# A change to a kernel

A Trainium2 kernel in raw Bass. Each change is traced through the code before it is run; then its result is given, and at the end why.

## The inputs

From the reference program:

~~~python
kernel_name = 'mk_flamingo_gated_d1_seqx_r2_8cf811'
~~~

The reference program's inputs, by name, type and shape:

~~~text
x: float32 [2, 2048, 512]
ctx_1024: float32 [2, 77, 512]
mask_BxS_ff1: float32 [2, 2048]
mask_BxS2_ik0: int32 [2, 77]
g_xattn: float32 [1]
g_ffn: float32 [1]
L0_xattn_Ws: float32 [512, 512]
L0_xattn_W: float32 [512, 512]
L0_xattn_w: float32 [512, 1]
L0_xattn_b: float32 [1, 512]
L0_xattn_Wcw: float32 [1, 512]
L0_xattn_bcw: float32 [1]
L0_xattn_Wcb: float32 [1, 512]
L0_xattn_bcb: float32 [1]
L0_ffn_clip_x: float32 [1]
L0_ffn_clip_down: float32 [1]
L0_ffn_w_gate: float32 [1408, 512]
L0_ffn_w_up: float32 [1408, 512]
L0_ffn_w_down: float32 [512, 1408]
~~~

## The kernel

This version passes the check below. Parts that the changes do not touch are left out, as marked.

~~~python
import concourse.bass as bass
from concourse import mybir
from contextlib import ExitStack
def flamingo_gated_block(nc, x, ctx_in, q_mask, g_xattn, g_ffn, Ws, W, w, b, Wcw, bcw, Wcb, bcb,
                         clip_x, clip_down, w_gate, w_up, w_down, out, h_spill):
    f32 = mybir.dt.float32
    bf16 = mybir.dt.bfloat16
    i32 = mybir.dt.int32
    i16 = mybir.dt.int16
    ALU = mybir.AluOpType
    ACT = mybir.ActivationFunctionType
    AX = mybir.AxisListType.X
    B, S, D = x.shape
    T = ctx_in.shape[1]
    I = w_gate.shape[0]
    P = 128
    TILES = B * S // P
    BT = S // P
    EC = D // P
# ... lines 20 to 24 left out
    NEG = -1e30
    PAD = -3e38
    EPS = 1e-5
    QMAX = 127.0
    MAGIC = 12582912.0
    XSLOT = 7
    STAGE = EC * T
    PIECES = 3 * STAGE
    PER_B, LAST = STAGE, 2 * STAGE
    WIDTH = (S, S - 512, 512)
    SLOT, NSLOT = 3 * S, 3
    UNITS = []
    for stage, sizes in enumerate(([3] * (STAGE // 3) + [STAGE % 3], [4] * (STAGE // 4), [12] * (STAGE // 12) + [4] * 2)):
        for n in sizes:
# ... lines 39 to 45 stand in the diff
    GB = -(-T // JT)
    assert S == Q4 * 512 and B == 2 and D == Q4 * P and T <= 32 * KG
    x_rows = x.rearrange("b s d -> (b s) d")
    out_rows = out.rearrange("b s d -> (b s) d")
    x_tiles = x_rows.rearrange("(t p) d -> p t d", p=P)
    stack = ExitStack()
    with stack:
        def sb(name, shape, dt=f32):
            return stack.enter_context(nc.sbuf_tensor(name, shape, dt))
        def sem(name):
            return stack.enter_context(nc.semaphore(name))
# ... lines 57 to 60 left out
        ring = big[:, 0:R0]
        F0 = R0 + EC * S
        xnT = big[:, R0:F0].rearrange("p (k c) -> p k c", k=EC)
        Z0 = F0 + 2 * S
        feat = big[:, F0:Z0].rearrange("p (s c) -> p s c", s=2)
# ... lines 66 to 68 left out
        ws_sb = big[:, Z0:Z0 + EC * D].rearrange("p (k e) -> p k e", k=EC)
# ... lines 70 to 77 left out
        def x_first(i):
            return early[:, i * D:(i + 1) * D] if i < FIT else late[:, (i - FIT) * D:(i - FIT + 1) * D]
        aux = sb("aux", [P, 7680])
        w_sb = aux[:, 0:2048].rearrange("p (k e) -> p k e", k=EC)
# ... lines 82 to 84 left out
        txtT = aux[:, 4096:4096 + EC * B * T].rearrange("p (k n) -> p k n", k=EC)
        wcb_bc = aux[:, 4736:4736 + 2 * EC * P].rearrange("p (c k m) -> p c k m", c=2, k=EC)
# ... lines 87 to 101 left out
        atxt = sb("atxt", [P, EC, B * T])
# ... lines 103 to 105 left out
        mask_last = sb("mask_last", [P, 1], i32)
        neg_last = sb("neg_last", [P, 1])
        rows16 = sb("rows16", [4 * EC, P])
        cols16 = sb("cols16", [P, 4, EC])
        wcol, bcol, cwcol = cols16[:, 0, :], cols16[:, 1, :], cols16[:, 2:4, :]
        scal = sb("scal", [P, 6])
        tg = sb("tg", [P, 2])
        sig = sb("sig", [P, 2])
        silu_warm = sb("silu_warm", [P, 2])
        maski = sb("maski", [P, KG, B], i32)
        negm = sb("negm", [P, KG, B])
        bn = sb("bn", [P, TILES, 6])
        mean = sb("mean", [P, TILES])
        var = sb("var", [P, TILES])
        rstd = sb("rstd", [P, TILES])
        ta = sb("ta", [P, TILES])
        tb = sb("tb", [P, TILES])
        mxn = sb("mxn", [P, TILES])
        mstd = sb("mstd", [P, TILES])
        smx = sb("smx", [P, Q4, Q4])
        block_sums = sb("block_sums", [P, 3, Q4])
        soft = sb("soft", [P, 3, TILES])
        num, den = soft[:, 0:2, :], soft[:, 2, :]
# ... lines 129 to 136 stand in the diff
        sgux = sb("sgux", [P, IC, 2])
        sd = sb("sd", [P, EC])
        hm = sb("hm", [P, RB * IC])
        ps = stack.enter_context(nc.psum_tensor("ps", [P, 8 * 512], f32))
        def bank(k):
            return ps[:, k * 512:(k + 1) * 512]
        def bankb(k):
            return bank(k).bitcast(bf16)
        LB = 7
        TB, FB, WB, AB, SOFTB = (3, 4), (5, 6), (7, 4), (2, 7, 7, 7), (3, 4, 3, 4)
        y_ready = sem("y_ready")
        out_stored = [sem(f"out_stored{k}") for k in range(3)]
        x_in = [sem(f"x_in{k}") for k in range(BT // 2)]
        xs_in = [sem(f"xs_in{k}") for k in range(4)]
        w_in = [sem(f"w_in{k}") for k in range(2)]
        ws_in = [sem(f"ws_in{k}") for k in range(2)]
        text_in = sem("text_in")
# ... lines 154 to 159 stand in the diff
        h_ready = sem("h_ready")
        h_stored = [sem(f"h_stored{k}") for k in range(SPILLED)]
        x1_ready = sem("x1_ready")
        scol_scaled = sem("scol_scaled")
        hq_ready = sem("hq_ready")
# ... lines 165 to 168 left out
        cols_ready = sem("cols_ready")
# ... lines 170 to 173 left out
        mask_in = sem("mask_in")
# ... lines 175 to 177 left out
        xn_transposed = sem("xn_transposed")
        projected = sem("projected")
        xnT_ready = sem("xnT_ready")
        feat_ready = sem("feat_ready")
        max_ready = sem("max_ready")
        sums_ready = sem("sums_ready")
        tanh_done = sem("tanh_done")
        shifted = sem("shifted")
        exp_done = sem("exp_done")
        soft_done = sem("soft_done")
# ... lines 188 to 200 left out
        wc_spread = sem("wc_spread")
        txt_transposed = sem("txt_transposed")
        txt_copied = sem("txt_copied")
        txt_projected = sem("txt_projected")
        atxt_ready = sem("atxt_ready")
# ... lines 206 to 210 left out
        soft_step = sem("soft_step")
# ... lines 212 to 214 left out
        mstd_step = sem("mstd_step")
# ... lines 216 to 228 left out
        def place(p):
            first, n, width = UNITS[UNIT_OF[p]]
            col = UNIT_OF[p] % NSLOT * SLOT + (p - first) * width
            return slice(col, col + width)
        def free_at(p):
            u = UNIT_OF[p]
            if u < NSLOT:
                return 0
            first, _, width = UNITS[u]
            before, n, old = UNITS[u - NSLOT]
            return before + min(n, -(-(p + 1 - first) * width // old))
# ... lines 240 to 248 stand in the diff
        FEATS, FEAT_AT = [], {}
        for ph in range(B * EC):
            turns = {3: (-17, -9, 2, 10), 5: (20, 30, 40, 50)}.get(ph, (10, 20, 30, 40))
            for part in range(Q4 if ph < EC + 2 else Q4 - 1):
                if ph:
                    for k in range(EC):
                        FEAT_AT[(ph - 1) * T + turns[part] + 2 * k] = len(FEATS), k
                FEATS.append((ph // EC, ph % EC, part, ph % 2, part * 512))
        for k in range(2):
            for i in range(EC):
                FEAT_AT[(B * EC - 1) * T + 10 + 12 * k + 2 * i] = len(FEATS), i
# ... lines 260 to 267 left out
        JOBS = [("gu", i) for i in range(IC)] + [("d", i) for i in range(EC)]
# ... lines 269 to 282 left out
        ROWQ = (Q4, Q4 - 1)
        MSTD_AT, SD_AT = 520, 530
        def store_out(sp, n):
            rb, j = order2[n // 4], n % 4
            sp.wait_ge(y_ready, n + 1)
            sp.dma_start(out_rows[(4 * rb + j) * P:(4 * rb + j + 1) * P, :], y[:, n % 3, :])\
              .then_inc(out_stored[n % 3], 16)
        @block.sync
        def _(sp):
# ... lines 292 to 298 stand in the diff
            def x_again(n):
                i = n % BT
                sp.dma_start(xs[:, i % 4, :], x_rows[(BT + i) * P:(BT + i + 1) * P, :]).then_inc(xs_in[i % 4], 16)
            def weight_in(job):
                kind, row = JOBS[job]
                if kind == "d":
                    sp.dma_start(wstage[:, :], w_down[row * P:(row + 1) * P, :]).then_inc(wt_in, 16)
                else:
                    sp.dma_start(wstage[:, 0:D], w_gate[row * P:(row + 1) * P, :]).then_inc(wt_in, 16)
                    sp.dma_start(wstage[:, D:2 * D], w_up[row * P:(row + 1) * P, :]).then_inc(wt_in, 16)
            for n in range(4):
                x_again(n)
            sp.wait_ge(crow_projected, 1)
            sp.wait_ge(txt_projected, EC)
            weight_in(0)
            for p in range(PIECES):
                if p in STATS_AT:
                    i = STATS_AT[p]
                    sp.wait_ge(stats_ready, BT + i + 1)
                    x_again(i + 4)
                if p in MAX1_AT and MAX1_AT[p] + 4 < BT:
                    i = MAX1_AT[p]
                    sp.wait_ge(max_ready, i + 1)
                    sp.wait_ge(xn_transposed, BT + i + 1)
                    x_again(i + 4)
                if p in QUANT_AT and QUANT_AT[p][1] == 3 and QUANT_AT[p][0] + 1 < NJOB:
                    sp.wait_ge(wq_ready, QUANT_AT[p][0] + 1)
                    weight_in(QUANT_AT[p][0] + 1)
            sp.wait_ge(max_ready, BT)
            sp.wait_ge(xn_transposed, TILES)
# ... lines 329 to 350 left out
            for n in range(TILES):
# ... lines 352 to 358 left out
                if q >= 1 and k < SPILLED and j % 2 == 0:
# ... lines 360 to 363 left out
                    sp.dma_start(h_slots[:, slot2[k], cut, :], h_spill[k][:, cut, :]).then_inc(h_loaded[k], 16)
            for n in range(TILES - 2, TILES):
                store_out(sp, n)
            for s in range(3):
                sp.wait_ge(out_stored[s], 16 * len(range(s, TILES, 3)))
        @block.gpsimd
        def _(pool):
# ... lines 371 to 378 left out
            pool.wait_ge(cols_ready, 1)
            nc.gpsimd.tensor_copy(wslide[:, :, 31:32], wcol.unsqueeze(2)).then_inc(wslide_ready, 1)
            for c, src in enumerate((g_xattn, g_ffn, clip_x, clip_down, bcw, bcb)):
                pool.dma_start(scal[:, c:c + 1], src.partition_broadcast(P)).then_inc(scal_in, 16)
            for part in range(Q4):
                for k in range(KG):
                    n = min(32, T - 32 * k)
                    pool.dma_start(maski[32 * part:32 * part + n, k, :], q_mask[:, 32 * k:32 * k + n].rearrange("b g -> g b"),
                                   allow_slow_non_contiguous=True).then_inc(mask_in, 16)
            for j in range(JT):
                n = len(range(j, T, JT))
                pool.dma_start(mask_last[32 * j:32 * j + n, :], q_mask[1:2, j::JT].rearrange("b g -> g b"),
                               allow_slow_non_contiguous=True).then_inc(mask_in, 16)
        @block.scalar
        def _(act):
            act.dma_start(rows16[0:EC, :], w.rearrange("(k p) o -> k (p o)", p=P)).then_inc(cols_in, 16)
# ... lines 395 to 403 stand in the diff
                                     ACT.Identity).then_inc(xnT_ready, 1)
            def copy_feat_first(part):
# ... lines 406 to 428 stand in the diff
            def exp_scores(bt, c):
                act.wait_ge(shifted, Q4 * bt + c + 1)
                es = e_sb[:, c, 0:ROWQ[bt] * KG * 32]
                nc.scalar.activation(es, es, ACT.Exp).then_inc(exp_done, 1)
            for u in range(UNIT_OF[EARLY], len(UNITS)):
                first, n, width = UNITS[u]
                at = u % NSLOT * SLOT
                unit = ring[:, at:at + n * width]
                act.wait_ge(sums_ready, first + n - EARLY)
                nc.scalar.activation(unit, unit, ACT.Tanh).then_inc(tanh_done, 1)
                if u in EXP_AFTER:
                    exp_scores(*EXP_AFTER[u])
            act.wait_ge(shifted, Q4 * B + 1)
            nc.scalar.activation(e_last, e_last, ACT.Exp).then_inc(exp_done, 1)
            act.wait_ge(soft_done, 1)
            for c in range(2):
                last = nc.scalar.activation(gate_ws[:, c, :], num[:, c, :], ACT.Tanh, bias=scal[:, 4 + c:5 + c])
            last.then_inc(ws_ready, 1)
            act.wait_ge(gates_ready, 1)
            nc.scalar.activation(silu_warm[:, :], tg[:, :], ACT.Silu)
            act.wait_ge(alpha_ready, 1)
            def scale_x(n):
# ... lines 451 to 453 left out
                nc.scalar.activation(xu[:, n % 2, :], xt[:, n % 3, :], ACT.Identity, bias=beta[:, n:n + 1],
                                     scale=alpha[:, n:n + 1]).then_inc(xu_ready, 1)
# ... lines 456 to 483 left out
            def scale_h(q, j):
                if q >= SLOTS and j == 0:
                    act.wait_ge(h_loaded[q - SLOTS], 16 * NC)
                part = h_slots[:, slot2[q], :, j * P:(j + 1) * P]
                nc.scalar.activation(h_int[:, slot2[q], :, j, 0:P], part, ACT.Copy, scale=gmax[:, 3:4]).then_inc(hu_ready, 1)
            def residual(n):
# ... lines 490 to 494 left out
                nc.scalar.activation(x1[:, n % 4, :], xres[n % XSLOT], ACT.Identity, bias=resB[:, g:g + 1],
                                     scale=resA[:, g:g + 1]).then_inc(x1_ready, 1)
# ... lines 497 to 504 left out
        def _(dve):
            steps = [0]
            def link(ins):
                steps[0] += 1
                ins.then_inc(dve_step, 1)
                dve.wait_ge(dve_step, steps[0])
            v = nc.vector
            def move(dst, src):
                return v.tensor_scalar(dst, src, 1.0, None, ALU.mult)
            def chained(lead, ops):
                for k, op in enumerate(ops):
                    if lead + k:
# ... lines 517 to 541 stand in the diff
                dve.wait_ge(stats_ready, first + n)
                chained(STAT * turn, mean_rstd_ops(slice(first, first + n)))
            def normalise(buf, i, turn):
                dve.wait_ge(dve_chain, STAT * (turn + 1))
                v.tensor_scalar(buf, buf, mean[:, i:i + 1], rstd[:, i:i + 1], ALU.subtract, ALU.mult)\
# ... lines 547 to 550 left out
            v.memset(negm[:, :, :], PAD)
            v.memset(neg_last[:, :], PAD)
            dve.wait_ge(cols_transposed, 1)
            v.tensor_copy(cols16[:, :, :], bank(7)[:, 0:4 * EC].rearrange("p (c k) -> p c k", c=4))\
             .then_inc(cols_ready, 1)
            def first_stats(g0, g1, turn):
                for g in range(g0, g1):
                    dve.wait_ge(x_in[g], 32)
                    for i in (2 * g, 2 * g + 1):
                        stats_of(x_first(i), i)
                block_stats(2 * g0, 2 * (g1 - g0), turn)
                for i in range(2 * g0, 2 * g1):
                    normalise(x_first(i), i, turn)
            def text_bias(e):
                dve.wait_ge(txt_projected, e + 1)
# ... lines 566 to 589 stand in the diff
                if p < PER_B:
                    src, bt = feat[:, e % 2, :], 0
                elif p < LAST:
                    src, bt = feat[:, e % 2, 0:S - 512], 1
                else:
                    home, col = LAST_FEAT[e]
                    src, bt = feat[:, home, col:col + 512], 1
                if free_at(p):
                    dve.wait_ge(scored, free_at(p))
                v.tensor_scalar(ring[:, place(p)], src, atxt[:, e, bt * T + t:bt * T + t + 1], None,
                                ALU.add).then_inc(sums_ready, 1)
            def copy_xnT(i):
                dve.wait_ge(xn_transposed, BT + i + 1)
                dve.wait_ge(projected, Q4 * EC)
                v.tensor_copy(xnT[:, :, i * P:(i + 1) * P], bank(TB[i % 2]).rearrange("p (k c) -> p k c", k=EC))\
                 .then_inc(xnT_ready, 1)
            def copy_feat(n):
                _, _, _, home, col = FEATS[n]
                dve.wait_ge(projected, n + 1)
                move(feat[:, home, col:col + 512], bank(FB[n % 2])).then_inc(feat_ready, 1)
            def soft_rho(bt):
                dve.wait_ge(scored, PER_B * (bt + 1))
                for k in range(KG):
                    v.tensor_scalar(rho_sb[:, k, :], bank(k), negm[:, k, bt:bt + 1], None, ALU.add).then_inc(rho_copied, 1)
# ... lines 614 to 658 left out
            def quantise_weights(job, step):
# ... lines 660 to 662 left out
                part = width // parts
# ... lines 664 to 668 left out
                elif step == 1:
                    dve.wait_ge(wt_step, lead + 1)
                    v.tensor_scalar(wsc[:, 0:parts], wsc[:, 0:parts], 1.0 / QMAX, None, ALU.mult).then_inc(wt_step, 1)
                    dve.wait_ge(wt_step, lead + 2)
                    v.reciprocal(wsc[:, 2:2 + parts], wsc[:, 0:parts]).then_inc(wt_step, 1)
                elif step == 2:
                    dve.wait_ge(wt_step, lead + 3)
                    for c in range(parts):
                        row_part = wstage[:, c * part:(c + 1) * part]
                        last = v.tensor_scalar(row_part, row_part, wsc[:, 2 + c:3 + c], MAGIC, ALU.mult, ALU.add)
                    last.then_inc(wt_step, 1)
                else:
# ... lines 681 to 683 left out
                    v.tensor_scalar(wq_sb[:, 0:width], whole, MAGIC, QMAX, ALU.subtract, ALU.min).then_inc(wq_ready, 1)
                    if kind == "d":
                        move(sd[:, row:row + 1], wsc[:, 0:1])
                    else:
                        move(sgu[:, row, :], wsc[:, 0:2])
            def copy_weights(job):
                kind, row = JOBS[job]
                cols = slice(row * P, (row + 1) * P)
                dve.wait_ge(wq_transposed, job + 1)
                if kind == "d":
                    move(wd[:, 0:8, cols], bankb(WB[0]).rearrange("p (j c) -> p j c", j=8))
                    move(wd[:, 8:IC, cols], bankb(WB[1])[:, 0:(IC - 8) * P]
                         .rearrange("p (j c) -> p j c", j=IC - 8)).then_inc(wq_copied, 1)
# ... lines 697 to 702 stand in the diff
                    dve.wait_ge(crow_projected, 1)
                    v.tensor_copy(crow[:, :, :, 0:T], bank(TB[0])[:, 0:2 * B * T].rearrange("p (c b t) -> p c b t", c=2, b=B))\
                     .then_inc(crow_ready, 1)
                if p == later(CROW_AT) + 1:
                    dve.wait_ge(crow_ready, 1)
                    v.tensor_copy(crow_last[:, :, :, :], crow[:, :, 1, 0:JT * GB].rearrange("p n (g j) -> p n j g", j=JT))
                if p in MAX0_AT:
                    i = MAX0_AT[p]
                    row_max(x_first(i), i)
                if p in STATS_AT:
                    i = STATS_AT[p]
                    dve.wait_ge(xs_in[i % 4], 16 * (i // 4 + 1))
                    stats_of(xs[:, i % 4, :], BT + i)
# ... lines 716 to 722 stand in the diff
                    i = NORM_AT[p]
                    dve.wait_ge(xs_in[i % 4], 16 * (BT // 4 + i // 4 + 1))
                    normalise(xs[:, i % 4, :], BT + i, 3)
                if p in MAX1_AT:
                    i = MAX1_AT[p]
                    row_max(xs[:, i % 4, :], BT + i).then_inc(max_ready, 1)
                if p in FEAT_COPY_AT:
                    if FEATS[FEAT_COPY_AT[p]][2] == 0 and p > T:
                        dve.wait_ge(sums_ready, T * (p // T) - EARLY)
# ... lines 732 to 735 left out
                    quantise_weights(*QUANT_AT[p])
                if p in RHO_AT:
                    soft_rho(RHO_AT[p])
                if p in SHIFT_AT:
                    soft_shift(*SHIFT_AT[p])
# ... lines 741 to 754 stand in the diff
                if p == later(SD_AT + 1):
                    dve.wait_ge(sd_transposed, 1)
                    v.tensor_copy(scol, bank(TB[0])).then_inc(scol_ready, 1)
                if p % T == 0:
                    dve.wait_ge(feat_ready, feats_before(p))
                    dve.wait_ge(atxt_ready, min(p // T, EC - 1) + 1)
                if p == EARLY:
# ... lines 762 to 785 stand in the diff
                scaled = v.reciprocal(gmax[:, 3:4], gmax[:, 2:3])
                if c:
                    scaled.then_inc(hscale_ready, 1)
# ... lines 789 to 796 stand in the diff
                if n >= 2:
                    dve.wait_ge(xq_transposed, n - 1)
                v.tensor_scalar(xq[:, n % 2, :], xu[:, n % 2, :], -QMAX - 1.0, QMAX, ALU.max, ALU.min)\
# ... lines 800 to 808 stand in the diff
                    if rb + 1 < RB and i in (1, 3, 5, 7):
                        quantise_x(4 * (rb + 1) + i // 2)
                    dve.wait_ge(silu_done, m + 1)
                    dve.wait_ge(up_done, m + 1)
# ... lines 813 to 816 left out
                    v.scalar_tensor_tensor(h_slots[:, rb % SLOTS, i, :], bank(3 + m % 3), sgux[:, i, 1:2],
                                           sg[:, m % 2, :], ALU.mult, ALU.mult).then_inc(h_ready, 1)
# ... lines 819 to 824 left out
            v.tensor_scalar(scol, scol, gmax[:, 2:3], tg[:, 1:2], ALU.mult, ALU.mult).then_inc(scol_scaled, 1)
            def clip_h(q, j):
                rows = slice(j * P, (j + 1) * P)
# ... lines 828 to 835 left out
            for q in range(RB):
                for j in range(4):
# ... lines 838 to 846 left out
                    v.tensor_tensor(y[:, n % 3, :], y[:, n % 3, :], x1[:, n % 4, :], ALU.add).then_inc(y_ready, 1)
        @block.tensor
        def _(pe):
            mm = nc.tensor.matmul
            def transpose_rows(buf, i):
                pe.wait_ge(xn_ready, i + 1)
                if i >= 2:
                    pe.wait_ge(xnT_ready, i - 1)
                for k in range(EC):
                    last = nc.tensor.transpose(bank(TB[i % 2])[:, k * P:(k + 1) * P], buf[:, k * P:(k + 1) * P], ident[:, :])
                last.then_inc(xn_transposed, 1)
            def project(n, steps=range(EC)):
                bt, e, part, _, _ = FEATS[n]
                if 0 in steps:
                    pe.wait_ge(xnT_ready, BT * bt + 4 * (part + 1))
                    if n >= 2:
                        pe.wait_ge(feat_ready, n - 1)
                for k in steps:
                    last = mm(bank(FB[n % 2]), w_sb[:, k, e * P:(e + 1) * P], xnT[:, k, part * 512:(part + 1) * 512],
                              start=(k == 0), stop=(k == EC - 1), skip_group_check=True)
                if EC - 1 in steps:
                    last.then_inc(projected, 1)
            def project_text(e):
                for k in range(EC):
                    last = mm(bank(AB[e])[:, 0:B * T], ws_sb[:, k, e * P:(e + 1) * P],
                              txtT[:, k, :], start=(k == 0), stop=(k == EC - 1))
                last.then_inc(txt_projected, 1)
            def keep_warm(n):
                for _ in range(n):
                    mm(bank(WB[0])[:, 0:P], identb[:, :], identb[:, :], start=True, stop=True)
            pe.wait_ge(consts_ready, 1)
# ... lines 878 to 883 stand in the diff
                    col = (k % 2) * B * T + bt * T
# ... lines 885 to 906 stand in the diff
                e, t = p // T % EC, p % T
                unit = ring[:, place(p)]
                if p == UNITS[UNIT_OF[p]][0]:
                    pe.wait_ge(tanh_done, UNIT_OF[p] + 1)
                if p < LAST:
                    k, g = t // 32, t % 32
                    for part in range(Q4 if p < PER_B else Q4 - 1):
                        last = mm(bank(k)[32 * part:32 * part + 32, :], wslide[:, e, 31 - g:63 - g],
                                  unit[:, part * 512:(part + 1) * 512], start=(e == 0 and g == 0), stop=True,
                                  skip_group_check=True)
                else:
                    j, g = t % JT, t // JT
                    last = mm(bank(LB)[32 * j:32 * j + 32, :], wslide[:, e, 31 - g:63 - g], unit,
                              start=(e == 0 and g == 0), stop=True, skip_group_check=True)
                last.then_inc(scored, 1)
            def transpose_last():
                pe.wait_ge(rho_copied, 2 * KG + 1)
                for c in range(Q4):
                    last = nc.tensor.transpose(bank(SOFTB[0])[:, c * P:(c + 1) * P], rho_sb[:, 0, c * P:(c + 1) * P],
                                               ident[:, :])
                last.then_inc(rho_transposed, 1)
            def transpose_scores(bt, c):
                if c >= 2:
                    pe.wait_ge(shifted, Q4 * bt + c - 1)
                for k in range(KG):
                    last = nc.tensor.transpose(bank(SOFTB[c])[:, k * P:(k + 1) * P], rho_sb[:, k, c * P:(c + 1) * P],
                                               ident[:, :])
                last.then_inc(rho_transposed, 1)
            def transpose_weights(job, half):
                kind, _ = JOBS[job]
                if half == 0:
# ... lines 938 to 940 left out
                    else:
                        pe.wait_ge(atxt_ready, EC)
# ... lines 943 to 946 left out
                for bk, col, src in chunks[4:] if half else chunks[:4]:
                    last = nc.tensor.transpose(bankb(WB[bk])[:, col:col + P], wq_sb[:, src:src + P], identb[:, :])
                if half:
                    last.then_inc(wq_transposed, 1)
            for p in range(PIECES):
                if p in TEXT_AT:
                    pe.wait_ge(ws_in[1], 16)
                    pe.wait_ge(atxt_ready, TEXT_AT[p])
                    project_text(TEXT_AT[p])
                if p == CROW_AT:
                    pe.wait_ge(wc_spread, 1)
                    pe.wait_ge(w_in[1], 16)
                    pe.wait_ge(xnT_ready, BT)
                    for c in range(2):
                        for k in range(EC):
                            last = mm(bank(TB[0])[:, c * B * T:(c + 1) * B * T], wcb_bc[:, c, k, :], txtT[:, k, :],
                                      start=(k == 0), stop=(k == EC - 1))
                    last.then_inc(crow_projected, 1)
                if p in NORM_AT:
                    if NORM_AT[p] == 0:
                        pe.wait_ge(crow_ready, 1)
# ... lines 968 to 973 stand in the diff
                if p == SD_AT + 1:
                    pe.wait_ge(sd_spread, 1)
                    for j in range(EC):
                        last = nc.tensor.transpose(bank(TB[0])[:, j * P:(j + 1) * P], sd_bc[:, j, :], ident[:, :])
                    last.then_inc(sd_transposed, 1)
                if p == PER_B:
                    pe.wait_ge(rho_copied, KG)
# ... lines 981 to 983 left out
                if p in TSCORE_AT:
                    bt, c = TSCORE_AT[p]
                    if c == 0:
                        pe.wait_ge(rho_copied, KG * (bt + 1))
                        pe.wait_ge(feat_ready, feats_before(p))
                    transpose_scores(bt, c)
                score(p)
            pe.wait_ge(shifted, Q4 * B)
            transpose_last()
# ... lines 993 to 999 stand in the diff
                if n >= 2:
                    pe.wait_ge(xqT_ready, n - 1)
                for k in range(EC):
                    last = nc.tensor.transpose(bankb(6 + n % 2)[:, k * P:(k + 1) * P],
                                               xq[:, n % 2, k * P:(k + 1) * P], identb[:, :])
                last.then_inc(xq_transposed, 1)
            pe.wait_ge(alpha_ready, 1)
            pe.wait_ge(wq_copied, IC + EC)
            def first_rows(t):
                pe.wait_ge(xqT_ready, t + 1)
                cols = slice(t * P, (t + 1) * P)
                for i in range(FIRST_STEPS):
                    for g in range(2):
                        for k in range(EC):
                            last = mm(bank(3 * g + i)[:, cols], wgu8[:, 2 * k + g, i * P:(i + 1) * P],
                                      xqT[:, 0, k, cols], start=(k == 0), stop=(k == EC - 1))
                        if t == BTL - 1:
                            last.then_inc(up_done if g else gate_done, 1)
# ... lines 1018 to 1023 left out
            for rb in range(RB):
                pe.wait_ge(xqT_ready, 4 * (rb + 1))
                for i in range(FIRST_STEPS if rb == 0 else 0, IC):
                    m = rb * IC + i
                    for g in range(2):
                        if m >= 3:
                            pe.wait_ge(silu_done if g == 0 else h_ready, m - 2)
                        for k in range(EC):
                            last = mm(bank(3 * g + m % 3), wgu8[:, 2 * k + g, i * P:(i + 1) * P],
# ... lines 1033 to 1042 left out
            for q in range(RB):
                for j in range(4):
# ... lines 1045 to 1048 left out
                    for i in range(IC):
                        last = mm(bank(n % 6), hq[:, q % 2, i, j * P:(j + 1) * P], wd[:, i, :],
# ... lines 1051 to 1073 left out
~~~

## The check

Each version is built for the chip and then run in the instruction-level simulator with its race detector on. The run must end, and the outputs must be finite and agree with the reference within bounds. A version can fail by a data race, a semaphore race, a deadlock, NaN or inf, wrong values, a read of memory that it has not written, or a refusal by the build. The simulator fills memory that was never written with NaN and refuses most reads of bytes that still belong to an earlier tile.

## Change 1, to the kernel above

~~~diff
--- before.py
+++ after.py
@@ -39,7 +39,7 @@
             UNITS.append((sum(u[1] for u in UNITS), n, WIDTH[stage]))
     assert sum(u[1] for u in UNITS) == PIECES
     UNIT_OF = [u for u, (_, n, _) in enumerate(UNITS) for _ in range(n)]
-    EARLY = 6
+    EARLY = 9
     KG = -(-T // 32)
     Q4 = 4
     JT = 4
@@ -129,8 +129,9 @@
         gate_ws = sb("gate_ws", [P, 2, TILES])
         resA = sb("resA", [P, TILES])
         resB = sb("resB", [P, TILES])
-        alpha = sb("alpha", [P, TILES])
-        beta = sb("beta", [P, TILES])
+        ab = sb("ab", [P, 2, TILES])
+        alpha, beta = ab[:, 0, :], ab[:, 1, :]
+        tgr = sb("tgr", [P, TILES])
         gmax = sb("gmax", [P, 4])
         wsc = sb("wsc", [P, 4])
         sgu = sb("sgu", [P, IC, 2])
@@ -154,6 +155,7 @@
         wq_ready = sem("wq_ready")
         wt_in = sem("wt_in")
         alpha_ready = sem("alpha_ready")
+        late_sums = sem("late_sums")
         sgux_ready = sem("sgux_ready")
         xu_ready = sem("xu_ready")
         xt_in = [sem(f"xt_in{k}") for k in range(3)]
@@ -240,9 +242,9 @@
         MAX0_AT = {12 + 4 * i: i for i in range(BT)}
         TEXT_AT = {2 + 12 * (e - 1): e for e in range(1, EC)}
         BIAS_AT = {later(at): e for at, e in TEXT_AT.items()}
-        CROW_AT = 8
+        SPREAD_AT, CROW_AT, MASK_AT = 18, 30, 82
         STATS_AT = {84 + 4 * i: i for i in range(BT)}
-        CHAIN_AT = {148 + 2 * k: k for k in range(3)}
+        CHAIN_AT = {148 + 2 * k: k for k in range(2)}
         NORM_AT = {164 + 6 * i: i for i in range(BT)}
         MAX1_AT = {at + 2: i for at, i in NORM_AT.items()}
         COPY_AT = {later(at): i for at, i in NORM_AT.items()}
@@ -292,7 +294,11 @@
             def x_pair(g):
                 for i in (2 * g, 2 * g + 1):
                     sp.dma_start(x_first(i), x_rows[i * P:(i + 1) * P, :]).then_inc(x_in[g], 16)
-            for g in range(BT // 2):
+            x_pair(0)
+            x_pair(1)
+            sp.dma_start(w_sb[:, :, 0:P], W.rearrange("(k p) e -> p k e", p=P)[:, :, 0:P]).then_inc(w_in[0], 16)
+            sp.dma_start(ws_sb[:, :, 0:P], Ws.rearrange("(k p) e -> p k e", p=P)[:, :, 0:P]).then_inc(ws_in[0], 16)
+            for g in range(2, BT // 2):
                 x_pair(g)
             sp.dma_start(ws_sb[:, :, P:D], Ws.rearrange("(k p) e -> p k e", p=P)[:, :, P:D]).then_inc(ws_in[1], 16)
             sp.dma_start(w_sb[:, :, P:D], W.rearrange("(k p) e -> p k e", p=P)[:, :, P:D]).then_inc(w_in[1], 16)
@@ -395,9 +401,8 @@
             for c, src in enumerate((b, Wcw, Wcb)):
                 act.dma_start(rows16[EC * (c + 1):EC * (c + 2), :], src.rearrange("o (k p) -> (o k) p", p=P))\
                    .then_inc(cols_in, 16)
+            act.wait_ge(x_in[0], 32)
             act.dma_start(txt, ctx_in.rearrange("b t d -> t b d")).then_inc(text_in, 16)
-            act.dma_start(w_sb[:, :, 0:P], W.rearrange("(k p) e -> p k e", p=P)[:, :, 0:P]).then_inc(w_in[0], 16)
-            act.dma_start(ws_sb[:, :, 0:P], Ws.rearrange("(k p) e -> p k e", p=P)[:, :, 0:P]).then_inc(ws_in[0], 16)
             def copy_first(i):
                 act.wait_ge(xn_transposed, i + 1)
                 nc.scalar.activation(xnT[:, :, i * P:(i + 1) * P], bank(TB[i % 2]).rearrange("p (k c) -> p k c", k=EC),
@@ -406,23 +411,39 @@
                 act.wait_ge(projected, part + 1)
                 nc.scalar.activation(feat[:, 0, part * 512:(part + 1) * 512], bank(FB[part % 2]), ACT.Identity)\
                   .then_inc(feat_ready, 1)
-            def early_tanh(part):
+            def early_tanh(part, t0, t1):
                 act.wait_ge(feat_ready, part + 1)
                 act.wait_ge(atxt_ready, 1)
                 cols = slice(part * 512, (part + 1) * 512)
-                for t in range(EARLY):
+                for t in range(t0, t1):
                     last = nc.scalar.activation(ring[:, t * S + part * 512:t * S + part * 512 + 512], feat[:, 0, cols], ACT.Tanh, bias=atxt[:, 0, t:t + 1])
                     if part == Q4 - 1 and t % 3 == 2:
                         last.then_inc(tanh_done, 1)
             for i in range(4):
                 copy_first(i)
+            act.wait_ge(txt_transposed, 1)
+            for h in range(2):
+                last = nc.scalar.activation(txtT[:, 2 * h:2 * h + 2, :],
+                                            bank(h)[:, 0:2 * B * T].rearrange("p (k n) -> p k n", k=2), ACT.Identity)
+            last.then_inc(txt_copied, 1)
             copy_feat_first(0)
-            for part in range(1, Q4):
-                for i in range(4 * part, 4 * part + 4):
-                    copy_first(i)
-                early_tanh(part - 1)
-                copy_feat_first(part)
-            early_tanh(Q4 - 1)
+            act.wait_ge(txt_projected, 1)
+            nc.scalar.activation(atxt[:, 0, :], bank(AB[0])[:, 0:B * T], ACT.Identity, bias=bcol[:, 0:1])\
+              .then_inc(atxt_ready, 1)
+            for i in range(4, 8):
+                copy_first(i)
+            early_tanh(0, 0, 6)
+            copy_feat_first(1)
+            early_tanh(1, 0, 6)
+            for i in range(8, 12):
+                copy_first(i)
+            early_tanh(0, 6, EARLY)
+            early_tanh(1, 6, EARLY)
+            early_tanh(2, 0, 6)
+            early_tanh(3, 0, 6)
+            act.wait_ge(late_sums, 3)
+            rest = ring[:, 6 * S:9 * S].rearrange("p (t r) -> p t r", t=3)[:, :, 1024:S]
+            nc.scalar.activation(rest, rest, ACT.Tanh).then_inc(tanh_done, 1)
             act.wait_ge(scal_in, 96)
             nc.scalar.activation(tg[:, :], scal[:, 0:2], ACT.Tanh)
             nc.scalar.activation(sig[:, :], scal[:, 2:4], ACT.Exp, scale=-1.0).then_inc(gates_ready, 1)
@@ -517,25 +538,26 @@
                         dve.wait_ge(dve_chain, lead + k)
                     ins = op()
                     ins.then_inc(dve_chain, 1)
-            def rsqrt_ops(o, a, tmp):
-                ops = [lambda: v.tensor_scalar(tmp.bitcast(i32), a.bitcast(i32), 1, None, ALU.logical_shift_right),
-                       lambda: v.tensor_scalar(o.bitcast(i32), tmp.bitcast(i32), -1.0, float(0x5f3759df),
-                                               ALU.mult, ALU.add)]
-                for _ in range(3):
-                    ops += [lambda: v.tensor_tensor(tmp, o, o, ALU.mult),
-                            lambda: v.scalar_tensor_tensor(tmp, tmp, -0.5, a, ALU.mult, ALU.mult),
-                            lambda: v.scalar_tensor_tensor(o, tmp, 1.5, o, ALU.add, ALU.mult)]
-                return ops
+            def rsqrt_ops(o, a, t, q):
+                return [lambda: v.tensor_scalar(o.bitcast(i32), a.bitcast(i32), -0.5, float(0x5f3759df),
+                                                ALU.mult, ALU.add),
+                        lambda: v.tensor_tensor(t, o, o, ALU.mult),
+                        lambda: v.tensor_tensor(t, t, a, ALU.mult),
+                        lambda: v.scalar_tensor_tensor(q, t, -10.0 / 3.0, t, ALU.add, ALU.mult),
+                        lambda: v.scalar_tensor_tensor(o, q, 5.0, o, ALU.add, ALU.mult),
+                        lambda: v.tensor_tensor(t, o, o, ALU.mult),
+                        lambda: v.scalar_tensor_tensor(t, t, -0.5 * 0.375 ** 3, a, ALU.mult, ALU.mult),
+                        lambda: v.scalar_tensor_tensor(o, t, 1.5 * 0.375, o, ALU.add, ALU.mult)]
             def mean_rstd_ops(s):
-                st, mn, vr, rs, a, c = bn[:, s, :], mean[:, s], var[:, s], rstd[:, s], ta[:, s], tb[:, s]
+                st, mn, rs = bn[:, s, :], mean[:, s], rstd[:, s]
+                a, c, q = ta[:, s], tb[:, s], var[:, s]
                 return [lambda: v.tensor_tensor(mn, st[:, :, 1], st[:, :, 4], ALU.add),
                         lambda: v.tensor_scalar(mn, mn, 0.5, None, ALU.mult),
                         lambda: v.tensor_tensor(a, st[:, :, 1], st[:, :, 4], ALU.subtract),
                         lambda: v.scalar_tensor_tensor(a, a, 0.25, a, ALU.mult, ALU.mult),
-                        lambda: v.tensor_tensor(c, st[:, :, 2], st[:, :, 5], ALU.add),
-                        lambda: v.scalar_tensor_tensor(vr, c, 1.0 / D, a, ALU.mult, ALU.add),
-                        lambda: v.tensor_scalar(c, vr, EPS, None, ALU.add)] + rsqrt_ops(rs, c, a)
-            STAT = 7 + 2 + 3 * 3
+                        lambda: v.scalar_tensor_tensor(c, st[:, :, 2], D * EPS, st[:, :, 5], ALU.add, ALU.add),
+                        lambda: v.scalar_tensor_tensor(c, c, 1.0 / D, a, ALU.mult, ALU.add)] + rsqrt_ops(rs, c, a, q)
+            STAT = 6 + 8
             def stats_of(src, i):
                 v.bn_stats(bn[:, i, :], src).then_inc(stats_ready, 1)
             def block_stats(first, n, turn):
@@ -566,24 +588,32 @@
                 v.tensor_scalar(atxt[:, e, :], bank(AB[e])[:, 0:B * T],
                                 bcol[:, e:e + 1], None, ALU.add).then_inc(atxt_ready, 1)
             first_stats(0, 2, 0)
-            dve.wait_ge(txt_transposed, 1)
-            v.tensor_copy(txtT[:, 0:2, :], bank(0)[:, 0:2 * B * T].rearrange("p (k n) -> p k n", k=2))
-            v.tensor_copy(txtT[:, 2:4, :], bank(1)[:, 0:2 * B * T].rearrange("p (k n) -> p k n", k=2))\
-             .then_inc(txt_copied, 1)
             first_stats(2, 4, 1)
-            text_bias(0)
             first_stats(4, BT // 2, 2)
-            dve.wait_ge(cols_ready, 1)
-            v.tensor_copy(wcb_bc, cwcol.unsqueeze(3).to_broadcast([P, 2, EC, P])).then_inc(wc_spread, 1)
-            dve.wait_ge(mask_in, 16 * (Q4 * KG + JT))
-            full = T // 32
-            v.tensor_scalar(negm[:, 0:full, :], maski[:, 0:full, :], -NEG, NEG, ALU.mult, ALU.add)
-            for part in range(Q4):
-                rows = slice(32 * part, 32 * part + T - 32 * full)
-                v.tensor_scalar(negm[rows, full:KG, :], maski[rows, full:KG, :], -NEG, NEG, ALU.mult, ALU.add)
-            for j in range(JT):
-                rows = slice(32 * j, 32 * j + len(range(j, T, JT)))
-                v.tensor_scalar(neg_last[rows, :], mask_last[rows, :], -NEG, NEG, ALU.mult, ALU.add)
+            for i in range(12, BT):
+                dve.wait_ge(xnT_ready, i)
+                dve.wait_ge(xn_transposed, i + 1)
+                v.tensor_copy(xnT[:, :, i * P:(i + 1) * P], bank(TB[i % 2]).rearrange("p (k c) -> p k c", k=EC))\
+                 .then_inc(xnT_ready, 1)
+            for part in (2, 3):
+                dve.wait_ge(feat_ready, part)
+                dve.wait_ge(projected, part + 1)
+                move(feat[:, 0, part * 512:(part + 1) * 512], bank(FB[part % 2])).then_inc(feat_ready, 1)
+            dve.wait_ge(feat_ready, Q4)
+            dve.wait_ge(atxt_ready, 1)
+            for t in range(6, EARLY):
+                v.tensor_scalar(ring[:, t * S + 1024:(t + 1) * S], feat[:, 0, 1024:S], atxt[:, 0, t:t + 1], None,
+                                ALU.add).then_inc(late_sums, 1)
+            def masks():
+                dve.wait_ge(mask_in, 16 * (Q4 * KG + JT))
+                full = T // 32
+                v.tensor_scalar(negm[:, 0:full, :], maski[:, 0:full, :], -NEG, NEG, ALU.mult, ALU.add)
+                for part in range(Q4):
+                    rows = slice(32 * part, 32 * part + T - 32 * full)
+                    v.tensor_scalar(negm[rows, full:KG, :], maski[rows, full:KG, :], -NEG, NEG, ALU.mult, ALU.add)
+                for j in range(JT):
+                    rows = slice(32 * j, 32 * j + len(range(j, T, JT)))
+                    v.tensor_scalar(neg_last[rows, :], mask_last[rows, :], -NEG, NEG, ALU.mult, ALU.add)
             dve.wait_ge(consts_ready, 2)
             def add_text(p):
                 e, t = p // T % EC, p % T
@@ -697,6 +727,11 @@
                 else:
                     move(wgu8[:, :, cols], bankb(WB[0]).rearrange("p (j c) -> p j c", j=2 * EC)).then_inc(wq_copied, 1)
             for p in range(EARLY, PIECES):
+                if p == SPREAD_AT:
+                    dve.wait_ge(cols_ready, 1)
+                    v.tensor_copy(wcb_bc, cwcol.unsqueeze(3).to_broadcast([P, 2, EC, P])).then_inc(wc_spread, 1)
+                if p == MASK_AT:
+                    masks()
                 if p in BIAS_AT:
                     text_bias(BIAS_AT[p])
                 if p == later(CROW_AT):
@@ -716,7 +751,7 @@
                 if p in CHAIN_AT:
                     k = CHAIN_AT[p]
                     dve.wait_ge(stats_ready, TILES)
-                    chained(STAT * 3 + 6 * k, mean_rstd_ops(slice(BT, TILES))[6 * k:6 * k + 6])
+                    chained(STAT * 3 + 7 * k, mean_rstd_ops(slice(BT, TILES))[7 * k:7 * k + 7])
                 if p in COPY_AT:
                     copy_xnT(COPY_AT[p])
                 if p in NORM_AT:
@@ -741,14 +776,22 @@
                 if p in SUMS_AT:
                     soft_sums(*SUMS_AT[p])
                 if p == MSTD_AT:
-                    v.tensor_scalar(mstd[:, :], var[:, :], EPS, None, ALU.add).then_inc(mstd_step, 1)
+                    v.tensor_tensor(ta[:, :], bn[:, :, 1], bn[:, :, 4], ALU.subtract)
+                    v.tensor_tensor(tb[:, :], bn[:, :, 2], bn[:, :, 5], ALU.add).then_inc(mstd_step, 1)
                     dve.wait_ge(mstd_step, 1)
-                    v.tensor_tensor(mstd[:, :], mstd[:, :], rstd[:, :], ALU.mult).then_inc(mstd_step, 1)
+                    v.scalar_tensor_tensor(ta[:, :], ta[:, :], 0.25, ta[:, :], ALU.mult, ALU.mult).then_inc(mstd_step, 1)
                     dve.wait_ge(mstd_step, 2)
+                    v.scalar_tensor_tensor(var[:, :], tb[:, :], 1.0 / D, ta[:, :], ALU.mult, ALU.add)\
+                     .then_inc(mstd_step, 1)
+                    dve.wait_ge(mstd_step, 3)
+                    v.scalar_tensor_tensor(mstd[:, :], var[:, :], EPS, rstd[:, :], ALU.add, ALU.mult)\
+                     .then_inc(mstd_step, 1)
+                    dve.wait_ge(mstd_step, 4)
                     v.tensor_tensor(mstd[:, :], mstd[:, :], mxn[:, :], ALU.mult)
                     dve.wait_ge(gates_ready, 1)
+                    v.tensor_scalar(tgr[:, :], rstd[:, :], tg[:, 0:1], None, ALU.mult)
                     v.tensor_scalar(sig[:, :], sig[:, :], 1.0, None, ALU.add).then_inc(mstd_step, 1)
-                    dve.wait_ge(mstd_step, 3)
+                    dve.wait_ge(mstd_step, 5)
                     v.reciprocal(sig[:, :], sig[:, :])
                 if p == SD_AT:
                     v.tensor_copy(sd_bc, sd[:, :].unsqueeze(2).to_broadcast([P, EC, P])).then_inc(sd_spread, 1)
@@ -762,24 +805,29 @@
                     dve.wait_ge(feat_ready, Q4)
                     dve.wait_ge(atxt_ready, 1)
                 add_text(p)
+            def weighted_mean(first, last):
+                link(v.reciprocal(den[:, first:last], den[:, first:last]))
+                return v.tensor_tensor(num[:, :, first:last], num[:, :, first:last],
+                                       den[:, first:last].unsqueeze(1).to_broadcast([P, 2, last - first]), ALU.mult)
+            dve.wait_ge(soft_step, 3 * Q4 * B)
+            link(weighted_mean(0, TILES - Q4))
             soft_last()
             dve.wait_ge(soft_step, 3 * Q4 * B + 3)
-            link(v.reciprocal(den[:, :], den[:, :]))
-            v.tensor_tensor(num[:, :, :], num[:, :, :], den[:, :].unsqueeze(1).to_broadcast([P, 2, TILES]), ALU.mult)\
-             .then_inc(soft_done, 1)
+            weighted_mean(TILES - Q4, TILES).then_inc(soft_done, 1)
             dve.wait_ge(ws_ready, 1)
-            link(v.tensor_tensor(ta[:, :], gate_ws[:, 0, :], rstd[:, :], ALU.mult))
-            link(v.tensor_scalar(resA[:, :], ta[:, :], tg[:, 0:1], 1.0, ALU.mult, ALU.add))
-            link(v.tensor_tensor(resB[:, :], resA[:, :], resA[:, :], ALU.mult))
-            link(v.tensor_tensor(resB[:, :], resB[:, :], var[:, :], ALU.mult))
+            link(v.tensor_tensor(ta[:, :], gate_ws[:, 0, :], tgr[:, :], ALU.mult))
+            link(v.scalar_tensor_tensor(resB[:, :], ta[:, :], 1.0, var[:, :], ALU.add, ALU.mult))
+            link(v.scalar_tensor_tensor(resB[:, :], ta[:, :], 1.0, resB[:, :], ALU.add, ALU.mult))
             link(v.tensor_scalar(resB[:, :], resB[:, :], EPS, None, ALU.add))
-            for op in rsqrt_ops(alpha[:, :], resB[:, :], tb[:, :]):
+            for op in rsqrt_ops(alpha, resB[:, :], tb[:, :], resA[:, :]):
                 link(op())
-            link(v.tensor_tensor(alpha[:, :], alpha[:, :], resA[:, :], ALU.mult))
-            link(v.tensor_tensor(tb[:, :], mstd[:, :], alpha[:, :], ALU.mult))
+            link(v.scalar_tensor_tensor(alpha, ta[:, :], 1.0, alpha, ALU.add, ALU.mult))
+            link(v.tensor_tensor(tb[:, :], mstd[:, :], alpha, ALU.mult))
             def scale_of(src, c, turn):
                 link(v.tensor_reduce(gmax[:, 0:1], src, AX, ALU.max, apply_absolute_value=True))
                 v.tensor_copy(bcast[:, :], gmax[:, 0:1].to_broadcast([P, P])).then_inc(max_spread, 1)
+                if turn == 1:
+                    link(v.scalar_tensor_tensor(beta, mean[:, :], -1.0, alpha, ALU.mult, ALU.mult))
                 dve.wait_ge(max_transposed, turn)
                 link(v.tensor_reduce(gmax[:, 1:2], bank(6)[:, 0:P], AX, ALU.max))
                 link(v.tensor_scalar(gmax[:, 2:3], gmax[:, 1:2], sig[:, c:c + 1], 1.0 / QMAX, ALU.mult, ALU.mult))
@@ -789,8 +837,7 @@
                 else:
                     link(scaled)
             scale_of(tb[:, :], 0, 1)
-            link(v.tensor_scalar(alpha[:, :], alpha[:, :], gmax[:, 3:4], None, ALU.mult))
-            v.scalar_tensor_tensor(beta[:, :], mean[:, :], -1.0, alpha[:, :], ALU.mult, ALU.mult).then_inc(alpha_ready, 1)
+            v.tensor_scalar(ab[:, :, :], ab[:, :, :], gmax[:, 3:4], None, ALU.mult).then_inc(alpha_ready, 1)
             v.tensor_scalar(sgux[:, :, :], sgu[:, :, :], gmax[:, 2:3], None, ALU.mult).then_inc(sgux_ready, 1)
             def quantise_x(n):
                 dve.wait_ge(xu_ready, n + 1)
@@ -800,9 +847,9 @@
                  .then_inc(xq_ready, 1)
             for n in range(4):
                 quantise_x(n)
+            v.tensor_scalar(resA[:, :], ta[:, :], 1.0, None, ALU.add)
             link(v.tensor_tensor(tb[:, :], ta[:, :], mean[:, :], ALU.mult))
-            link(v.tensor_tensor(tb[:, :], gate_ws[:, 1, :], tb[:, :], ALU.subtract))
-            link(v.tensor_scalar(resB[:, :], tb[:, :], tg[:, 0:1], None, ALU.mult))
+            link(v.scalar_tensor_tensor(resB[:, :], gate_ws[:, 1, :], tg[:, 0:1], tb[:, :], ALU.mult, ALU.subtract))
             for rb in range(RB):
                 for i in range(IC):
                     m = rb * IC + i
@@ -878,6 +925,10 @@
             pe.wait_ge(cols_in, 64)
             nc.tensor.transpose(bank(7)[:, 0:4 * EC], rows16[:, :], ident[0:4 * EC, 0:4 * EC])\
               .then_inc(cols_transposed, 1)
+            pe.wait_ge(cols_ready, 1)
+            keep_warm(60)
+            for i in range(4):
+                transpose_rows(x_first(i), i)
             pe.wait_ge(text_in, 16)
             for k in range(EC):
                 for bt in range(B):
@@ -885,22 +936,21 @@
                     last = nc.tensor.transpose(bank(k // 2)[:, col:col + T], txt[:, bt, k * P:(k + 1) * P],
                                                ident[0:T, 0:T])
             last.then_inc(txt_transposed, 1)
-            pe.wait_ge(cols_ready, 1)
-            keep_warm(60)
-            for i in range(4):
-                transpose_rows(x_first(i), i)
+            pe.wait_ge(w_in[0], 16)
+            project(0)
             pe.wait_ge(txt_copied, 1)
             pe.wait_ge(ws_in[0], 16)
             project_text(0)
-            pe.wait_ge(w_in[0], 16)
-            project(0)
+            for i in range(4, 8):
+                transpose_rows(x_first(i), i)
+            project(1)
             keep_warm(24)
-            for part in range(1, Q4):
-                for i in range(4 * part, 4 * part + 4):
-                    transpose_rows(x_first(i), i)
-                project(part)
-                if part == 1:
-                    keep_warm(16)
+            for i in range(8, 12):
+                transpose_rows(x_first(i), i)
+            for k in range(EC):
+                project(2, (k,))
+                transpose_rows(x_first(12 + k), 12 + k)
+            project(3)
             pe.wait_ge(wslide_ready, 1)
             pe.wait_ge(atxt_ready, 1)
             def score(p):
@@ -968,6 +1018,8 @@
                     transpose_rows(xs[:, NORM_AT[p] % 4, :], BT + NORM_AT[p])
                 if p in FEAT_AT:
                     n, k = FEAT_AT[p]
+                    if n == Q4 and k == 0:
+                        pe.wait_ge(w_in[1], 16)
                     project(n, (k,))
                 if p in WT_AT:
                     transpose_weights(*WT_AT[p])
@@ -993,7 +1045,7 @@
             keep_warm(100)
             pe.wait_ge(max_spread, 1)
             nc.tensor.transpose(bank(6)[:, 0:P], bcast[:, :], ident[:, :]).then_inc(max_transposed, 1)
-            keep_warm(40)
+            keep_warm(28)
             FIRST_STEPS = 3
             def transpose_xq(n):
                 pe.wait_ge(xq_ready, n + 1)
~~~

### Trace

1. Hunks in order.
 - `EARLY` 6 to 9.
 - `ab` holds `alpha` and `beta`; `tgr` and semaphore `late_sums` are new.
 - `SPREAD_AT`=18, `CROW_AT`=30, `MASK_AT`=82; `CHAIN_AT` goes from three entries to two.
 - SP issues the first columns of `w_sb` and `ws_sb`; ACT waits `x_in[0]` before the `txt` load.
 - ACT takes the `txtT` copies (banks 0, 1), `atxt[:,0]` (bank 2), tiles 0..11, feat parts 0 and 1, and a split early tanh.
 - DVE: new `rsqrt_ops` and `mean_rstd_ops` (`STAT`=14), tiles 12..15, feat parts 2 and 3, late sums for t=6..8, masks as a function.
 - In the loop: spread, masks, chain, MSTD block. Tail: `weighted_mean` in two parts, `resA`/`resB`/`alpha`/`beta` recomputed.
 - PE: front reordered, wait on `w_in[1]` moved, 28 warm matmuls.

2. Sizes. S=2048, D=512, so EC=4, BT=16, TILES=32. `txtT` fills 4096..4712, 616=4·2·T with T=77, and STAGE=308. Stage 0 has units of 3 pieces, SLOT=3·2048, NSLOT=3. Pieces 0..8 are units 0..2, at columns t·2048.

3. Does EARLY=9 keep the tanh count? `early_tanh(3, 0, 6)` increments at t=2 and t=5, giving 2. The `rest` activation adds 1, giving 3. The ACT loop begins at UNIT_OF[9]=3, and its first wait is `sums_ready` >= 9+3-9=3. PE waits 1, 2, 3 for units 0, 1, 2. Parts 0 and 1 of t=6..8 precede `rest` on the in-order ACT. Parts 2 and 3 are columns 1024:2048, written by DVE with three `late_sums` increments, all of which ACT awaits. DVE at p=9 has free_at=0+min(3,1)=1, so it waits `scored` 1. The counts agree.

4. Could ring slot 2 still hold a first x tile? `row_max(x_first(i), i)` runs at p=12..72 in the old code, after DVE has filled all three slots, so those tiles cannot lie in the ring.

5. Is `xnT_ready` ambiguous with two writers? ACT gives 1..12. DVE tile 12 waits `xnT_ready` 12 and `xn_transposed` 13, then gives 13; tiles 13..15 follow. PE tile 14 waits 13, tile 15 waits 14. Increments by different engines are separated by a wait. `feat_ready`: ACT gives 1, 2; DVE waits 2 then gives 3, waits 3 then gives 4. `atxt_ready`: ACT gives 1, and `text_bias(1)` needs `txt_projected` 2, which PE issues after `atxt_ready` 1. No mixing.

6. Does the new front cycle?
 - PE: tiles 0..3 (tile 3 needs `xnT_ready` 2), text transposes, `project(0)` (needs 4), then `txt_copied`.
 - ACT: copies 0..3, `txtT` after `txt_transposed`, then feat 0 after `projected` 1, then `txt_projected`. PE supplies each in that order.
 - PE then does tiles 4..7 and `project(1)` (needs 8); ACT copies 4..7, tanh, feat 1 at `projected` 2, then copies 8..11.
 - PE `project(2,(0,))` needs `xnT_ready` 12 and `feat_ready` 1. Tiles 14, 15 need DVE copies 12, 13, reached after `first_stats(4, 8, 2)`, which shows no wait on PE.
 - `project(3)` needs 16 and `feat_ready` 2. DVE then moves parts 2 and 3 at `projected` 3 and 4. No cycle.

7. PSUM banks. Text transposes use 0/1; ACT reads them and PE waits `txt_copied`, with `atxt_ready` before scoring. Bank 2 is read by ACT before `atxt_ready`. Bank 7 warming follows `cols_ready`, so DVE's read is over. Projections 2 and 3 use banks 5 and 6 behind `feat_ready` 1 and 2. Interleaved transposes use banks 3/4. No pair collides.

8. Does ACT read `bcol` before DVE writes it? ACT waits `txt_projected` 1, which PE issues after `pe.wait_ge(cols_ready, 1)`. Ordered through PE. The `txtT` writes finish at `txt_copied`, before PE reads.

9. Does a projection use unloaded `w_sb` columns? n=0..3 have e=0, columns 0:128, behind `w_in[0]`. n=4 is FEAT_AT[10], where the new wait on `w_in[1]` stands. Closed.

10. CROW at 30: PE waits `wc_spread`. DVE gives it at p=18 after needing `scored` 9+1=10. Bank 3 is free by `xnT_ready` 16. SP's `weight_in(0)` now waits for PE's step 30; it already waited for `project_text(3)` at step 26. QUANT_AT is left out, so whether a first quantisation could stand at DVE 27..29 is not visible. `later` is also left out: BIAS_AT uses later(2), which must be at least 9 for `range(EARLY, PIECES)`. The old code only shows that at least 6 suffices. Neither can be decided from printed lines.

11. Masks at 82 precede `soft_rho(0)`, which waits `scored` 308. The `negm` memset precedes them on DVE, which by then has waited on `dve_chain` increments of its own later instructions. Closed.

12. Is the new reciprocal root right? The first step gives bits·(-0.5)+magic. With t=a·y², the next gives o=y(t²-10t/3+5), which is 8/3 of the third-order update. The last gives o(0.5625-0.5·0.375³·a·o²), which equals Y(1.5-0.5aY²) for Y=0.375o. An initial error near 3.4 % becomes about 1e-4, then about 1e-8. Input c is (M2 sums + D·EPS)/D + a, which is variance+EPS. The VectorE page states fp32 computation with integers converted, so the integer step rounds only low seed bits.

13. Chain counts: 6+8=14 ops. Turns 0..2 end at 42; the loop halves start at 42 and 49 and end at 56; `normalise(..., 3)` waits 14·4=56. Equal.

14. MSTD: `var` was scratch; it is rebuilt before `mstd` uses it. Increments 1, 2, 3, 4 each have a wait, and `sig` gives 5 and is awaited. `tgr` precedes that increment on DVE and reads `tg` after `gates_ready`. The Trainium skill warns that a same-engine read after write needs a semaphore; each dependent read here has one, or follows a later instruction's increment.

15. Softmax tail. Batch 1 has ROWQ=3, so chunked sums cover tiles 0..27 and `soft_last` covers 28..31. `weighted_mean(0, 28)` waits `soft_step` 24, the second waits 27. Each column is divided once.

16. Tail algebra: `ta`=g·rstd·tg, so resA=ta+1. resB is (ta+1)²·var+EPS. `resA` is scratch during the root and rewritten later. Final resB=gate1·tg-ta·mean equals the old (gate1-g·rstd·mean)·tg. `beta` is linked before `ab` is scaled by `gmax[:,3:4]`, itself linked. `resA` is written ahead of the linked `resB`, so whatever orders `resB` for ACT covers it.

17. Weighing. Every printed order and value closes. The riskiest new access is ACT's in-place tanh over columns 1024:2048 of t=6..8, closed by `act.wait_ge(late_sums, 3)`. What remains is the unseen value of `later(2)` and the first quantisation step, either of which could only produce a hang. The forecast is a pass.

Verdict before the run: it passes the check (chance of passing: 77 in 100).

### Result

The version passed the check. It also gave the right result on a Trainium2 chip.

## Why change 1 passed

A near version failed with a data race:

~~~text
RaceCondition: Single-core race (core 0)
READ(aux) without proper synchronization with prior op WRITE(aux) that updates w_in1 to 16, but this READ only waited on w_in1 >= 0. The prior op is SDMA packets on HWDGE queue of SP (qSPDynamicHW) engines 0,1,2,3,4,5,6,7,8,9,10,11,12,13,14,15 (#19 on engine 0).
Prior Instruction I-71 :  SP DMACopy out=[dt.float32@aux_set+128:[[7680, 128], [512, 4], [1, 384]]] in=[dt.float32@in_L0_xattn_W_dram_set+128:[[512, 128], [65536, 4], [1, 384]]] queue=qSPDynamicHW mode=Copy oob_is_err=True cce_op=AluOpType.bypass single_packet=False ant_dge_precooked=True  update:S[w_in1]+=16
[cut]
~~~

From that version to this one:

~~~diff
--- before.py
+++ after.py
@@ -1019,4 +1019,6 @@
                 if p in FEAT_AT:
                     n, k = FEAT_AT[p]
+                    if n == Q4 and k == 0:
+                        pe.wait_ge(w_in[1], 16)
                     project(n, (k,))
                 if p in WT_AT:
~~~

The place most easily broken is the load of `w_sb[:, :, P:D]`, which SP issues with `.then_inc(w_in[1], 16)`. Before the change, PE waited on it at `CROW_AT = 8`. The first projection with e=1 is n=4, and `FEAT_AT` puts its k=0 step at p=10, so the wait came first. Moving `CROW_AT` to 30 puts that wait behind steps 10, 12, 14 and 16 of the same projection, which read `w_sb[:, k, 128:256]`. The added `if n == Q4 and k == 0: pe.wait_ge(w_in[1], 16)` restores the order; later projections follow it on PE.

The near version lacks only those two lines. Its message names the DMA write into `aux` at offset 128, 384 columns wide in each of 4 blocks, which is exactly `w_sb[:, :, P:D]`, and a read that "only waited on w_in1 >= 0". The reader is not named; it is likely PE's matmul of `project(4, (0,))` at p=10. The rule comes from the message: a read of DMA-written bytes must be ordered after that DMA's completion, here by a wait on its semaphore. The Trainium skill agrees: only the full increment of 16 means that the data has landed. The near version on a chip: not run.

The trace in hindsight. The forecast was right. Step 9 decided it: n=4 at `FEAT_AT[10]` has the wait on `w_in[1]`. Step 17 ranked the `late_sums` tanh as riskiest instead.

Step 10 is false in "after needing `scored` 9+1=10": the spread at p=18 stands before `add_text(18)`, and `add_text(17)` needed only `scored` 9. Step 4 is false in "after DVE has filled all three slots": by p=12 in the old code DVE had written pieces 6..11, slots 2 and 0; slot 1 held ACT's pieces 3..5. Step 1 is false in "wait on `w_in[1]` moved": the diff adds a second wait at n=4, and the one at `CROW_AT` stays.

Step 10's doubts about `later(2)` and the first quantisation rested on left-out lines; the pass shows that neither hangs. Step 15 leans on the unprinted `soft_last`.

To carry over. When a step that carries a DMA wait is moved later on an engine, list every earlier reader on that engine which relied on the wait, and find the first one's own wait before it reads the loaded columns.
